# A change to a kernel

A Trainium2 kernel in Tile for eight cores. Each change is traced through the code before it is run; then its result is given, and at the end why.

## The inputs

From the reference program:

~~~python
kernel_name = 'mk_perceiver_d1_seqx_r2_09b28c'
~~~

The reference program's inputs, by name, type and shape, before any split over the cores:

~~~text
x: bfloat16 [8, 128, 512]
ctx_1024: bfloat16 [8, 2048, 512]
L0_xattn_Wq: bfloat16 [512, 512]
L0_xattn_Wk: bfloat16 [512, 512]
L0_xattn_Wv: bfloat16 [512, 512]
L0_xattn_Wo: bfloat16 [512, 512]
L0_xattn_bo: bfloat16 [512]
L0_attn_wq: bfloat16 [512, 1024]
L0_attn_wk_down: bfloat16 [512, 64]
L0_attn_wv_down: bfloat16 [512, 64]
L0_attn_wk_up: bfloat16 [32, 128]
L0_attn_wv_up: bfloat16 [32, 128]
L0_attn_wo: bfloat16 [1024, 512]
L0_ffn_Wg: bfloat16 [512, 8]
L0_ffn_Wu: bfloat16 [8, 512, 1024]
L0_ffn_Wd: bfloat16 [8, 1024, 512]
L0_ffn_W1: bfloat16 [512, 1024]
L0_ffn_W2: bfloat16 [1024, 512]
~~~

## The kernel

This version passes the check below.

~~~python
from concourse import mybir
import concourse.bass as bass
from concourse import masks
AF = mybir.ActivationFunctionType
ALU = mybir.AluOpType
AX = mybir.AxisListType
BF = mybir.dt.bfloat16
F32 = mybir.dt.float32
RANK = ("core_a", "core_b", "hbm")
def input_shard_spec():
    return {"x": (RANK, None, None), "ctx_1024": (RANK, None, None)}
def kernel(tc, ins, outs):
    nc = tc.nc
    out = outs[0]
    from contextlib import ExitStack
    with ExitStack() as es:
        cst = es.enter_context(tc.tile_pool(name="cst", bufs=1))
        wts = es.enter_context(tc.tile_pool(name="wts", bufs=1))
        wk = es.enter_context(tc.tile_pool(name="wk", bufs=2))
        pm = es.enter_context(tc.psum_pool(name="pm", bufs=2))
        ps = es.enter_context(tc.psum_pool(name="ps", bufs=4))
        pa = es.enter_context(tc.psum_pool(name="pa", bufs=1))
        x_bf = cst.tile([128, 512], BF, name="x_bf")
        nc.sync.dma_start(out=x_bf[:], in_=ins["x"].rearrange("o n d -> (o n) d"))
        def wload(name, key, k, n, eng=nc.sync, src=None):
            t = wts.tile([128, k, n], BF, name=name)
            s = ins[key][:, :] if src is None else src
            eng.dma_start(out=t[:], in_=s.rearrange("(k p) n -> p k n", p=128))
            return t
        exp_ = es.enter_context(tc.tile_pool(name="exp_", bufs=10))
        big = tc.tile_pool(name="big", bufs=1)
        bigp = big.__enter__()
        ctx = ins["ctx_1024"]
        ctxT = [None] * 4
        def load_ctx(c, parts=1):
            ctxT[c] = bigp.tile([128, 4, 512], BF, name="ctxT", bufs=4)
            w = 512 // parts
            for i in range(parts):
                nc.sync.dma_start_transpose(out=ctxT[c][:, :, i * w:(i + 1) * w],
                                            in_=ctx[0, c * 512 + i * w:c * 512 + (i + 1) * w, :])
        def wbig(name, key, eng):
            t = bigp.tile([128, 4, 512], BF, name=name)
            eng.dma_start(out=t[:], in_=ins[key].rearrange("(k p) n -> p k n", p=128))
            return t
        wk_t = wbig("wk_t", "L0_xattn_Wk", nc.scalar)
        load_ctx(0)
        wv_t = wbig("wv_t", "L0_xattn_Wv", nc.scalar)
        wq_t = wbig("wq_t", "L0_xattn_Wq", nc.scalar)
        for c in range(1, 4):
            load_ctx(c)
        seq = [("L0_ffn_W1", None, 4), ("L0_ffn_W2", None, 8)]
        for e in range(8):
            seq += [("L0_ffn_Wu", e, 4), ("L0_ffn_Wd", e, 8)]
        ffw = []
        def load_ffn(pool, tag, cnt):
            for _ in range(cnt):
                key, e, k = seq[len(ffw)]
                t = pool.tile([128, k, 4096 // k], BF, name=tag)
                src = ins[key][:, :] if e is None else ins[key][e]
                nc.sync.dma_start(out=t[:], in_=src.rearrange("(k p) n -> p k n", p=128))
                ffw.append(t)
        wo_t = wload("wo_t", "L0_xattn_Wo", 4, 512)
        bo_t = cst.tile([128, 512], BF, name="bo_t")
        nc.sync.dma_start(out=bo_t[0:1, :], in_=ins["L0_xattn_bo"].rearrange("(o d) -> o d", o=1))
        awq_t = wload("awq_t", "L0_attn_wq", 4, 1024)
        dn_t = wts.tile([128, 4, 128], BF, name="dn_t")
        nc.sync.dma_start(out=dn_t[:, :, 0:64], in_=ins["L0_attn_wk_down"].rearrange("(k p) n -> p k n", p=128))
        nc.sync.dma_start(out=dn_t[:, :, 64:128], in_=ins["L0_attn_wv_down"].rearrange("(k p) n -> p k n", p=128))
        kup = wts.tile([128, 2, 128], BF, name="kup")
        vup = wts.tile([128, 2, 128], BF, name="vup")
        nc.gpsimd.memset(kup[:], 0.0)
        nc.gpsimd.memset(vup[:], 0.0)
        for g in range(2):
            nc.sync.dma_start(out=kup[g * 32:(g + 1) * 32, g, :], in_=ins["L0_attn_wk_up"][:, :])
            nc.sync.dma_start(out=vup[64 + g * 32:64 + (g + 1) * 32, g, :], in_=ins["L0_attn_wv_up"][:, :])
        awo_t = wload("awo_t", "L0_attn_wo", 8, 512)
        wg_t = wload("wg_t", "L0_ffn_Wg", 4, 8)
        load_ffn(exp_, "fw", 10)
        ident = cst.tile([128, 128], BF, name="ident")
        masks.make_identity(nc, ident[:])
        cmask = cst.tile([128, 4, 128], BF, name="cmask")
        nc.gpsimd.memset(cmask[:], 0.0)
        nc.gpsimd.affine_select(out=cmask[:], in_=cmask[:], pattern=[[0, 4], [1, 128]],
                                compare_op=ALU.is_ge, fill=-30000.0, base=0, channel_multiplier=-1)
        nc.scalar.preload_act_table_set("natural_log_exp_and_others")
        zw = cst.tile([128, 512], BF, name="zw")
        nc.vector.memset(zw[:], 0.0)
        eps = cst.tile([128, 1], F32, name="eps")
        nc.vector.memset(eps[:], 1e-5)
        ones = cst.tile([128, 128], BF, name="ones")
        nc.vector.memset(ones[:], 1.0)
        wz = pm.tile([128, 512], F32, name="mm")
        def warm(dst, rhs, n=1):
            for _ in range(n):
                nc.tensor.matmul(dst, zw[:, 0:128], rhs, start=True, stop=True, skip_group_check=True)
        warm(wz[:], zw[:], 12)
        def layernorm(src, name):
            st = wk.tile([128, 6], F32, name="ln_st")
            nc.vector.bn_stats(st[:], src)
            mv = wk.tile([128, 2], F32, name="ln_mv")
            nc.vector.bn_aggr(mv[:], st[:])
            lv = wk.tile([128, 1], F32, name="ln_lv")
            nc.scalar.activation(lv[:], mv[:, 1:2], AF.Ln, bias=eps[:])
            rs = wk.tile([128, 1], F32, name="ln_rs")
            nc.scalar.activation(rs[:], lv[:], AF.Exp, scale=-0.5)
            o = cst.tile([128, 512], BF, name=name)
            for i in range(2):
                sl = slice(i * 256, (i + 1) * 256)
                nc.vector.tensor_scalar(out=o[:, sl], in0=src[:, sl], scalar1=mv[:, 0:1], scalar2=rs[:],
                                        op0=ALU.subtract, op1=ALU.mult)
            return o
        def transposed(src, n, name):
            o = cst.tile([128, n, 128], BF, name=name)
            t = pm.tile([128, n, 128], BF, name="mm")
            h = n // 2
            for k in range(n):
                nc.tensor.transpose(t[:, k, :], src[:, k * 128:(k + 1) * 128], ident[:])
                if k == h - 1:
                    nc.scalar.copy(o[:, 0:h], t[:, 0:h])
            nc.vector.tensor_copy(o[:, h:], t[:, h:])
            return o
        qbd = cst.tile([128, 4, 256], BF, name="qbd")
        nc.gpsimd.memset(qbd[:], 0.0)
        xln = layernorm(x_bf[:], "xln")
        def qproj():
            xlnT = transposed(xln, 4, "xlnT")
            qp = pm.tile([128, 4, 128], F32, name="mm")
            for j in range(4):
                for k in range(4):
                    nc.tensor.matmul(qp[:, j, :], wq_t[:, k, j * 128:(j + 1) * 128], xlnT[:, k, :],
                                     start=(k == 0), stop=(k == 3))
            nc.vector.tensor_copy(qbd[0:64, :, 0:128], qp[0:64])
            nc.vector.tensor_copy(qbd[64:128, :, 128:256], qp[64:128])
        oacc = [pa.tile([128, 4, 65], F32, name=f"oacc{i}") for i in range(2)]
        for c in range(4):
            KT = bigp.tile([128, 4, 512], BF, name="KT", bufs=2)
            va = bigp.tile([128, 4, 8, 65], BF, name="va", bufs=2)
            nc.gpsimd.memset(va[:, :, :, 64:65], 1.0)
            for j in range(4):
                kp = pm.tile([128, 512], F32, name="mm")
                for k in range(4):
                    nc.tensor.matmul(kp[:], wk_t[:, k, j * 128:(j + 1) * 128], ctxT[c][:, k, :],
                                     start=(k == 0), stop=(k == 3))
                nc.vector.tensor_copy(KT[:, j, :], kp[:])
            for u in range(4):
                vp = pm.tile([128, 8, 64], F32, name="mm")
                for k in range(4):
                    nc.tensor.matmul(vp[:], ctxT[c][:, k, u * 128:(u + 1) * 128], wv_t[:, k, :],
                                     start=(k == 0), stop=(k == 3))
                if u % 2 == 0:
                    nc.scalar.copy(va[:, u, :, 0:64], vp[:])
                else:
                    nc.vector.tensor_copy(va[:, u, :, 0:64], vp[:])
            if c == 0:
                qproj()
            for u in range(4):
                m = c * 4 + u
                pt = wk.tile([128, 8, 128], BF, name="pt", bufs=3)
                for i in range(2):
                    sp = ps.tile([128, 512], F32, name="sp")
                    for jj in range(2):
                        j = i * 2 + jj
                        nc.tensor.matmul(sp[:, jj * 256:(jj + 1) * 256], KT[:, j, u * 128:(u + 1) * 128], qbd[:, j, :],
                                         start=True, stop=True)
                    nc.scalar.activation(pt[:, i * 4:(i + 1) * 4, :], sp[:].rearrange("p (h n) -> p h n", h=4),
                                         AF.Exp, scale=0.125)
                for h in range(8):
                    nc.tensor.matmul(oacc[h // 4][:, h % 4, :], pt[:, h, :], va[:, u, h, :],
                                     start=(m == 0 and h % 4 == 0), stop=(m == 15), skip_group_check=True)
        big.__exit__(None, None, None)
        late = es.enter_context(tc.tile_pool(name="late", bufs=5, reuse_waits="tile"))
        load_ffn(late, "fl", 5)
        rs = wk.tile([128, 8, 1], F32, name="rs")
        on = cst.tile([128, 8, 64], BF, name="on")
        for i in range(2):
            hs = slice(i * 4, i * 4 + 4)
            nc.vector.reciprocal(rs[:, hs, :], oacc[i][:, :, 64:65])
            nv = 4 if i == 0 else 2
            nc.vector.tensor_tensor(out=on[:, i * 4:i * 4 + nv, :], in0=oacc[i][:, 0:nv, 0:64],
                                    in1=rs[:, i * 4:i * 4 + nv, :].broadcast_to([128, nv, 64]), op=ALU.mult)
            for h in range(nv, 4):
                nc.scalar.activation(on[:, i * 4 + h, :], oacc[i][:, h, 0:64], AF.Copy, scale=rs[:, i * 4 + h, :])
        wz = pm.tile([128, 512], F32, name="mm")
        warm(wz[:], zw[:], 4)
        res = pa.tile([128, 512], F32, name="oacc0")
        nc.tensor.matmul(res[:], ident[:], x_bf[:], start=True, stop=False, skip_group_check=True)
        nc.tensor.matmul(res[:], ones[0:1, :], bo_t[0:1, :], start=False, stop=False, skip_group_check=True)
        wz = pa.tile([128, 512], F32, name="oacc1")
        oT = transposed(on[:].rearrange("p h d -> p (h d)"), 4, "oT")
        for k in range(4):
            nc.tensor.matmul(res[:], oT[:, k, :], wo_t[:, k, :], start=False, stop=(k == 3), skip_group_check=True)
        oTf = oT[:].rearrange("p a b -> p (a b)")
        warm(wz[:], oTf, 5)
        spm = []
        for g in range(2):
            sp = ps.tile([128, 4, 128], F32, name="sp")
            nc.tensor.matmul(sp[:], ident[:], cmask[:], start=True, stop=False, skip_group_check=True)
            spm.append(sp)
        x1n = layernorm(res[:], "x1n")
        x1T = transposed(x1n, 4, "x1T")
        lat = pm.tile([128, 128], F32, name="mm")
        for k in range(4):
            nc.tensor.matmul(lat[:], dn_t[:, k, :], x1T[:, k, :], start=(k == 0), stop=(k == 3))
        latT = cst.tile([128, 128], BF, name="latT")
        nc.vector.tensor_copy(latT[:], lat[:])
        q2 = cst.tile([128, 8, 128], BF, name="q2")
        kvs = cst.tile([128, 4, 128], BF, name="kvs")
        for g in range(2):
            qq = ps.tile([128, 4, 128], F32, name="sp")
            for hh in range(4):
                h = g * 4 + hh
                for k in range(4):
                    nc.tensor.matmul(qq[:, hh, :], awq_t[:, k, h * 128:(h + 1) * 128], x1T[:, k, :],
                                     start=(k == 0), stop=(k == 3))
            if g == 0:
                kv = pm.tile([128, 4, 128], F32, name="mm")
                for g2 in range(2):
                    nc.tensor.matmul(kv[:, g2, :], kup[:, g2, :], latT[:], start=True, stop=True)
                nc.tensor.matmul(kv[:, 2:4, :], latT[:], vup[:], start=True, stop=True)
                nc.scalar.copy(q2[:, 0:4, :], qq[:])
                nc.vector.tensor_copy(kvs[:], kv[:])
            else:
                nc.scalar.copy(q2[:, 4:6, :], qq[:, 0:2, :])
                nc.vector.tensor_copy(q2[:, 6:8, :], qq[:, 2:4, :])
        sm = pm.tile([128, 8, 1], F32, name="mm")
        yn = cst.tile([128, 8, 128], BF, name="yn")
        yT = cst.tile([128, 8, 128], BF, name="yT")
        r2 = cst.tile([128, 8, 1], F32, name="r2")
        p2s = []
        for g in range(2):
            sp = spm[g]
            hs = slice(g * 4, g * 4 + 4)
            nc.tensor.matmul(sp[:], kvs[:, g, :], q2[:, hs, :], start=False, stop=True, skip_group_check=True)
            p2 = wk.tile([128, 4, 128], BF, name="p2")
            nc.scalar.activation(p2[:], sp[:], AF.Exp, scale=float(128 ** -0.5))
            p2s.append(p2)
        warm(wz[:], q2[:, 4:8, :], 4)
        yps = []
        for g in range(2):
            p2 = p2s[g]
            hs = slice(g * 4, g * 4 + 4)
            yp = ps.tile([128, 4, 128], F32, name="sp")
            for hh in range(4):
                nc.tensor.matmul(sm[:, g * 4 + hh, :], p2[:, hh, :], ones[:, 0:1], start=True, stop=True)
            for hh in range(4):
                nc.tensor.matmul(yp[:, hh, :], p2[:, hh, :], kvs[:, 2 + g, :], start=True, stop=True)
            yps.append(yp)
            nc.vector.reciprocal(r2[:, hs, :], sm[:, hs, :])
            nc.vector.tensor_tensor(out=yn[:, g * 4:g * 4 + 2, :], in0=yp[:, 0:2, :],
                                    in1=r2[:, g * 4:g * 4 + 2, :].broadcast_to([128, 2, 128]), op=ALU.mult)
            for hh in range(2, 4):
                nc.scalar.activation(yn[:, g * 4 + hh, :], yp[:, hh, :], AF.Copy, scale=r2[:, g * 4 + hh, :])
        warm(wz[:], p2s[1][:], 4)
        for g in range(2):
            hs = slice(g * 4, g * 4 + 4)
            t = pm.tile([128, 4, 128], BF, name="mm")
            for hh in range(4):
                nc.tensor.transpose(t[:, hh, :], yn[:, g * 4 + hh, :], ident[:])
            if g == 0:
                nc.scalar.copy(yT[:, hs, :], t[:])
            else:
                nc.vector.tensor_copy(yT[:, hs, :], t[:])
            for k in range(g * 4, g * 4 + 4):
                nc.tensor.matmul(res[:], yT[:, k, :], awo_t[:, k, :], start=False, stop=(k == 7), skip_group_check=True)
        warm(wz[:], yT[:, 4:8, :], 6)
        x2n = layernorm(res[:], "x2n")
        x2T = transposed(x2n, 4, "x2T")
        lg = pm.tile([128, 8], F32, name="mm")
        for k in range(4):
            nc.tensor.matmul(lg[:], x2T[:, k, :], wg_t[:, k, :], start=(k == 0), stop=(k == 3))
        lgs = wk.tile([128, 8], F32, name="lgs")
        nc.vector.tensor_copy(lgs[:], lg[:])
        mx = wk.tile([128, 8], F32, name="mx")
        nc.vector.max(out=mx[:], in_=lgs[:])
        nm = wk.tile([128, 1], F32, name="nm")
        nc.vector.tensor_scalar_mul(nm[:], mx[:, 0:1], -1.0)
        ex = wk.tile([128, 8], F32, name="ex")
        nc.scalar.activation(ex[:], lgs[:], AF.Exp, bias=nm[:])
        mk = wk.tile([128, 8], F32, name="mk")
        nc.vector.tensor_scalar(out=mk[:], in0=lgs[:], scalar1=mx[:, 1:2], scalar2=None, op0=ALU.is_ge)
        ds = wk.tile([128, 1], F32, name="ds")
        cw = wk.tile([128, 8], F32, name="cw")
        nc.vector.scalar_tensor_tensor(out=cw[:], in0=ex[:], scalar=1.0, in1=mk[:], op0=ALU.mult, op1=ALU.mult,
                                       accum_out=ds[:])
        nc.vector.reciprocal(ds[:], ds[:])
        nc.vector.tensor_scalar(out=cw[:], in0=cw[:], scalar1=ds[:], scalar2=None, op0=ALU.mult)
        acc = cst.tile([128, 512], F32, name="x2c")
        nc.vector.tensor_copy(acc[:], res[:])
        for e in range(-1, 8):
            if len(ffw) < 18 and e >= 0:
                load_ffn(exp_, "fw", min(2, 18 - len(ffw)))
            u_t, d_t = ffw[2 * e + 2], ffw[2 * e + 3]
            hT = wk.tile([128, 8, 128], BF, name="hT")
            for i in range(2):
                hp = ps.tile([128, 4, 128], F32, name="sp")
                for ff in range(4):
                    f = i * 4 + ff
                    for k in range(4):
                        nc.tensor.matmul(hp[:, ff, :], u_t[:, k, f * 128:(f + 1) * 128], x2T[:, k, :],
                                         start=(k == 0), stop=(k == 3))
                nc.scalar.activation(hT[:, i * 4:(i + 1) * 4, :], hp[:], AF.Gelu)
            yp = pm.tile([128, 512], F32, name="mm")
            for f in range(8):
                nc.tensor.matmul(yp[:], hT[:, f, :], d_t[:, f, :], start=(f == 0), stop=(f == 7))
            nacc = wk.tile([128, 512], F32 if e < 7 else BF, name="nacc" if e < 7 else "fin")
            sc = 1.0 if e < 0 else cw[:, e:e + 1]
            nc.vector.scalar_tensor_tensor(out=nacc[:], in0=yp[:], scalar=sc, in1=acc[:], op0=ALU.mult, op1=ALU.add)
            acc = nacc
        every = cst.tile([128, 8, 512], BF, name="every")
        with tc.collective(replica_groups=[list(range(8))], shared_outs=[every[:]], sems=1) as cc:
            (recv,) = cc.sems
            cc.remote_dma_broadcast_einops(every[:], acc[:], remote_sem=recv, repeat="R p f -> S p R f")
            cc.wait_inc(recv, 16, acquire=[every[:]])
        nc.sync.dma_start(out=out.rearrange("r p f -> p r f"), in_=every[:])
~~~

## The check

Each version is built for the chip and then run in the instruction-level simulator with its race detector on. The run must end, and the outputs must be finite and agree with the reference within bounds. A version can fail by a data race, a semaphore race, a deadlock, NaN or inf, wrong values, a read of memory that it has not written, or a refusal by the build. The simulator fills memory that was never written with NaN and refuses most reads of bytes that still belong to an earlier tile. Tile gives a tile its slot at its first write; tiles of one tag take their slots in the order in which the code first writes them, while other ready work may be reordered; a deadlock over slots is found when the kernel is built. The race detector takes semaphore waits and drains, with what follows from them, as order. Queue order serves between TensorE's matmuls and transposes, except in the row-tile case below; on another engine it does not order a compute instruction's write after an earlier compute instruction's read, whatever the distance. It also counts as data races, when nothing orders them, two engines on one PSUM bank and 32-partition quadrant, reads included; two matmuls from different row tiles of one tiling mode into one bank and quadrant; and two Pool instructions in which different Q7 cores both read or both write the same 16 partitions, the cores being counted from each operand's start partition. A wait on an engine's compute instruction covers its earlier compute instructions. Most reads of SBUF or PSUM bytes last written under another tensor's name are refused, padding included.

## Change 1, to the kernel above

~~~diff
--- before.py
+++ after.py
@@ -89,6 +89,13 @@
         nc.vector.memset(eps[:], 1e-5)
         ones = cst.tile([128, 128], BF, name="ones")
         nc.vector.memset(ones[:], 1.0)
+        iota = cst.tile([128, 256], F32, name="iota")
+        nc.gpsimd.iota(iota[:], pattern=[[1, 256]], base=0, channel_multiplier=0,
+                       allow_small_or_imprecise_dtypes=True)
+        tri = cst.tile([128, 128], BF, name="tri")
+        nc.gpsimd.memset(tri[:], 1.0)
+        nc.gpsimd.affine_select(out=tri[:], in_=tri[:], pattern=[[1, 128]],
+                                compare_op=ALU.is_gt, fill=0.0, base=0, channel_multiplier=-1)
         wz = pm.tile([128, 512], F32, name="mm")
         def warm(dst, rhs, n=1):
             for _ in range(n):
@@ -272,40 +279,118 @@
         nc.vector.tensor_copy(lgs[:], lg[:])
         mx = wk.tile([128, 8], F32, name="mx")
         nc.vector.max(out=mx[:], in_=lgs[:])
-        nm = wk.tile([128, 1], F32, name="nm")
-        nc.vector.tensor_scalar_mul(nm[:], mx[:, 0:1], -1.0)
-        ex = wk.tile([128, 8], F32, name="ex")
-        nc.scalar.activation(ex[:], lgs[:], AF.Exp, bias=nm[:])
-        mk = wk.tile([128, 8], F32, name="mk")
-        nc.vector.tensor_scalar(out=mk[:], in0=lgs[:], scalar1=mx[:, 1:2], scalar2=None, op0=ALU.is_ge)
-        ds = wk.tile([128, 1], F32, name="ds")
-        cw = wk.tile([128, 8], F32, name="cw")
-        nc.vector.scalar_tensor_tensor(out=cw[:], in0=ex[:], scalar=1.0, in1=mk[:], op0=ALU.mult, op1=ALU.mult,
-                                       accum_out=ds[:])
-        nc.vector.reciprocal(ds[:], ds[:])
-        nc.vector.tensor_scalar(out=cw[:], in0=cw[:], scalar1=ds[:], scalar2=None, op0=ALU.mult)
-        acc = cst.tile([128, 512], F32, name="x2c")
-        nc.vector.tensor_copy(acc[:], res[:])
+        mi = wk.tile([128, 8], mybir.dt.uint32, name="mi")
+        nc.vector.max_index(out=mi[:], in_max=mx[:], in_values=lgs[:])
+        mif = wk.tile([128, 2], F32, name="mif")
+        nc.vector.tensor_copy(mif[:], mi[:, 0:2])
+        mk1 = wk.tile([128, 8], BF, name="mk1")
+        nc.vector.tensor_scalar(out=mk1[:], in0=iota[:, 0:8], scalar1=mif[:, 0:1], scalar2=None, op0=ALU.is_equal)
+        mk = wk.tile([128, 8], BF, name="mk")
+        nc.vector.scalar_tensor_tensor(out=mk[:], in0=iota[:, 0:8], scalar=mif[:, 1:2], in1=mk1[:],
+                                       op0=ALU.is_equal, op1=ALU.add)
+        ct = pm.tile([128, 16], F32, name="mm")
+        nc.tensor.matmul(ct[0:1, 0:8], ones[:, 0:1], mk[:], start=True, stop=False, skip_group_check=True)
+        for e in range(7):
+            nc.tensor.matmul(ct[0:1, 9 + e:16], ones[:, 0:1], mk[:, e:e + 1].broadcast_to([128, 7 - e]),
+                             start=False, stop=(e == 6), skip_group_check=True)
+        dt_ = pm.tile([128, 8], F32, name="mm")
+        nc.tensor.matmul(dt_[:], tri[:], mk[:], start=True, stop=False, skip_group_check=True)
+        for e in range(7):
+            nc.tensor.matmul(dt_[:, e + 1:8], ones[:], mk[:, e:e + 1].broadcast_to([128, 7 - e]),
+                             start=False, stop=(e == 6), skip_group_check=True)
+        cti = wk.tile([1, 16], mybir.dt.int32, name="cti")
+        nc.vector.memset(cti[:], 0.0)
+        nc.vector.tensor_scalar(out=cti[0:1, 0:8], in0=ct[0:1, 0:8], scalar1=1.0, scalar2=None, op0=ALU.max)
+        nc.vector.tensor_scalar(out=cti[0:1, 9:16], in0=ct[0:1, 9:16], scalar1=256.0, scalar2=None, op0=ALU.min)
+        dst = wk.tile([128, 2], F32, name="dst")
+        junk = wk.tile([128, 8], F32, name="junk")
+        for i in range(2):
+            nc.vector.scalar_tensor_tensor(out=junk[:], in0=iota[:, 0:8], scalar=mif[:, i:i + 1], in1=dt_[:],
+                                           op0=ALU.is_equal, op1=ALU.mult, accum_out=dst[:, i:i + 1])
+        P1 = wk.tile([128, 256], BF, name="P1", bufs=1)
+        nc.vector.tensor_scalar(out=P1[:], in0=iota[:], scalar1=dst[:, 0:1], scalar2=None, op0=ALU.is_equal)
+        P = wk.tile([128, 256], BF, name="P", bufs=1)
+        nc.vector.scalar_tensor_tensor(out=P[:], in0=iota[:], scalar=dst[:, 1:2], in1=P1[:],
+                                       op0=ALU.is_equal, op1=ALU.add)
+        xcT = cst.tile([128, 4, 384], BF, name="xcT")
+        nc.gpsimd.memset(xcT[:, :, 256:384], 0.0)
+        for i in range(2):
+            xp = pm.tile([128, 2, 256], F32, name="mm")
+            for kk in range(2):
+                k = i * 2 + kk
+                nc.tensor.matmul(xp[:, kk, :], x2n[:, k * 128:(k + 1) * 128], P[:], start=True, stop=True)
+            if i == 0:
+                nc.scalar.copy(xcT[:, 0:2, 0:256], xp[:])
+            else:
+                nc.vector.tensor_copy(xcT[:, 2:4, 0:256], xp[:])
+        df = wk.tile([128, 1], F32, name="df")
+        nc.vector.tensor_tensor(out=df[:], in0=mx[:, 0:1], in1=mx[:, 1:2], op=ALU.subtract)
+        nc.scalar.activation(df[:], df[:], AF.Tanh, scale=0.5)
+        cw = wk.tile([128, 2], F32, name="cw")
+        nc.vector.tensor_scalar(out=cw[:, 0:1], in0=df[:], scalar1=0.5, scalar2=0.5, op0=ALU.mult, op1=ALU.add)
+        nc.vector.tensor_scalar(out=cw[:, 1:2], in0=df[:], scalar1=-0.5, scalar2=0.5, op0=ALU.mult, op1=ALU.add)
+        Pa = wk.tile([128, 256], BF, name="Pa", bufs=1)
+        nc.vector.tensor_scalar(out=Pa[:], in0=iota[:], scalar1=dst[:, 0:1], scalar2=cw[:, 0:1],
+                                op0=ALU.is_equal, op1=ALU.mult)
+        Pb = wk.tile([128, 256], BF, name="Pb", bufs=1)
+        nc.vector.tensor_scalar(out=Pb[:], in0=iota[:], scalar1=dst[:, 1:2], scalar2=cw[:, 1:2],
+                                op0=ALU.is_equal, op1=ALU.mult)
+        Pw = wk.tile([128, 256], BF, name="Pw", bufs=1)
+        nc.vector.tensor_tensor(out=Pw[:], in0=Pa[:], in1=Pb[:], op=ALU.add)
+        PwT = cst.tile([128, 2, 128], BF, name="PwT")
+        t = pm.tile([128, 2, 128], BF, name="mm")
+        for i in range(2):
+            nc.tensor.transpose(t[:, i, :], Pw[:, i * 128:(i + 1) * 128], ident[:])
+        nc.vector.tensor_copy(PwT[:], t[:])
+        ycT = cst.tile([128, 4, 384], BF, name="ycT")
+        n_r, o_v = [], []
+        for e in range(8):
+            n_r.append(nc.tensor.value_load(cti[0:1, e:e + 1], min_val=1, max_val=128))
+            o_v.append(nc.vector.value_load(cti[0:1, 8 + e:9 + e], min_val=0, max_val=256))
         for e in range(-1, 8):
             if len(ffw) < 18 and e >= 0:
                 load_ffn(exp_, "fw", min(2, 18 - len(ffw)))
             u_t, d_t = ffw[2 * e + 2], ffw[2 * e + 3]
             hT = wk.tile([128, 8, 128], BF, name="hT")
+            if e >= 0:
+                xe = wk.tile([128, 4, 128], BF, name="xe", bufs=3)
+                nc.vector.tensor_copy(xe[:], xcT[:, :, bass.ds(o_v[e], 128)])
+                sr = nc.tensor.shape_register(0)
+                nc.tensor.move_shape([sr], [[(1, n_r[e])]])
             for i in range(2):
                 hp = ps.tile([128, 4, 128], F32, name="sp")
                 for ff in range(4):
                     f = i * 4 + ff
                     for k in range(4):
-                        nc.tensor.matmul(hp[:, ff, :], u_t[:, k, f * 128:(f + 1) * 128], x2T[:, k, :],
-                                         start=(k == 0), stop=(k == 3))
+                        if e < 0:
+                            o_, r_ = hp[:, ff, :], x2T[:, k, :]
+                        else:
+                            o_ = hp[:, ff, :].shape_from_register(sr)
+                            r_ = xe[:, k, :].shape_from_register(sr)
+                        nc.tensor.matmul(o_, u_t[:, k, f * 128:(f + 1) * 128], r_, start=(k == 0), stop=(k == 3))
                 nc.scalar.activation(hT[:, i * 4:(i + 1) * 4, :], hp[:], AF.Gelu)
-            yp = pm.tile([128, 512], F32, name="mm")
-            for f in range(8):
-                nc.tensor.matmul(yp[:], hT[:, f, :], d_t[:, f, :], start=(f == 0), stop=(f == 7))
-            nacc = wk.tile([128, 512], F32 if e < 7 else BF, name="nacc" if e < 7 else "fin")
-            sc = 1.0 if e < 0 else cw[:, e:e + 1]
-            nc.vector.scalar_tensor_tensor(out=nacc[:], in0=yp[:], scalar=sc, in1=acc[:], op0=ALU.mult, op1=ALU.add)
-            acc = nacc
+            if e < 0:
+                for f in range(8):
+                    nc.tensor.matmul(res[:], hT[:, f, :], d_t[:, f, :], start=False, stop=False, skip_group_check=True)
+            else:
+                yp = pm.tile([128, 4, 128], F32, name="mm")
+                for j in range(4):
+                    for f in range(8):
+                        nc.tensor.matmul(yp[:, j, :].shape_from_register(sr), d_t[:, f, j * 128:(j + 1) * 128],
+                                         hT[:, f, :].shape_from_register(sr), start=(f == 0), stop=(f == 7))
+                nc.vector.tensor_copy(ycT[:, :, bass.ds(o_v[e], 128)], yp[:])
+        for b in range(2):
+            t = ps.tile([128, 4, 128], BF, name="sp")
+            for j in range(4):
+                nc.tensor.transpose(t[:, j, :], ycT[:, j, b * 128:(b + 1) * 128], ident[:])
+            yc = wk.tile([128, 512], BF, name="yc")
+            if b == 0:
+                nc.vector.tensor_copy(yc[:], t[:].rearrange("p a b -> p (a b)"))
+            else:
+                nc.scalar.copy(yc[:], t[:].rearrange("p a b -> p (a b)"))
+            nc.tensor.matmul(res[:], PwT[:, b, :], yc[:], start=False, stop=(b == 1), skip_group_check=True)
+        acc = wk.tile([128, 512], BF, name="fin")
+        nc.scalar.copy(acc[:], res[:])
         every = cst.tile([128, 8, 512], BF, name="every")
         with tc.collective(replica_groups=[list(range(8))], shared_outs=[every[:]], sems=1) as cc:
             (recv,) = cc.sems
~~~

### Trace

1. Hunks in order.
 - Constants: `iota` [128,256] F32, and `tri` [128,128] BF, both built on Pool in `cst`.
 - Router: the softmax over eight columns goes. `max_index`, the one-hot `mk1`, `mk` with ones at both choices, counts `ct`, ranks `dt_` (tag "mm"), `cti` int32 and `dst` come in.
 - Gather: `P1`, `P`, `xcT` [128,4,384], through `xp` (tag "mm").
 - Weights: `df`, `cw`, `Pa`, `Pb`, `Pw`, `PwT`. Registers `n_r` on TensorE and `o_v` on VectorE.
 - Expert loop: `xe`, a shape register `sr`, matmuls of `n_r[e]` columns into `hp` ("sp") and `yp` ("mm"), and a copy into `ycT` at offset `o_v[e]`. The shared expert accumulates into `res`.
 - Tail: transposes of `ycT`, scatter through `PwT` into `res`, then `fin`. The old `x2c` and `nacc` go.

2. Constants. `affine_select` keeps 1.0 where i - p > 0, so `tri[p,i]` is 1 for i > p. As `lhsT` it counts tokens before i, as a rank needs. Pool touches only SBUF here, and both tiles are written over their whole extent.

3. Counts. `ct[0:1, 0:8]` has start=True, which clears the bits of the bank's quadrant. Then e=0 writes columns 9..15 (width 7), e=3 writes 12..15 (width 4), e=6 writes 15 (width 1). Is the missing start on columns 9..15 harmful? Their bits are clear, so the first write overwrites and later ones add, as the Trainium skill states under PSUM. Column 8 is never written, and the reads are `0:8` and `9:16`. `cti` column 8 comes from the memset, giving offset 0 for e=0. Column 9 holds expert 0's count, the offset of expert 1. This closes.

4. Ranks. `dt_` takes the `tri` product over all 8 columns with start=True, then adds expert totals to columns e+1..7. `dst` selects the entry at each token's two experts. 128 tokens times 2 choices fill slots 0..255 once each. 0/1 values in BF and sums in F32 are exact.

5. Gather. `xp` [128,2,256] F32 is 2048 bytes, one bank. `xcT` columns 0:256 come from the two evacuations and 256:384 from the memset. The window `bass.ds(o_v[e], 128)` ends at most at 256+128=384, so `xe` reads only written bytes, within bounds.

6. Weights. Two-way softmax equals 0.5 + 0.5·tanh(d/2) for the first choice, which `cw` computes; the second has the opposite sign. `Pw` is transposed into a BF PSUM tile with whole unit-step pairs. Values agree.

7. Space, in bytes per partition.
 - `cst`: 30528 retained and 7936 new, 38464.
 - `wts`: 22592. `exp_`: 10×8192=81920.
 - `big`: three weights 12288, `ctxT` 16384, `KT` 8192, `va` 8320, 45184. `late` needs 40960 in that place.
 - `wk`: `pt` 6144, `p2` 2048, `hT` 4096, `fin` 2048, `xe` 3072, five P tiles 2560, `yc` 2048, 22016; small tiles about 1100.
 - Sum about 211300, against 208 KiB = 212992. It fits, by about 1.7 KB, on the approximate usable size. PSUM stays at 2+4+2=8 banks.

8. Shared expert, e=-1. `hp` is written in all four 128-column groups by full matmuls and read whole. Its output goes to `res` with start=False, where earlier writes left the bits set, so it adds. `layernorm(res[:])` and these writes touch one tile, so Tile orders them.

9. Routed expert, e=0. `n_r[0]` is loaded from `cti[0:1, 0:1]`, the number of tokens that chose expert 0. The eight counts sum to 256, averaging 32; at most two could be 128. `move_shape([sr], [[(1, n_r[e])]])` sets that count, and `hp[:, ff, :].shape_from_register(sr)` makes each matmul write columns 0..n-1 of its 128-column group. With n=32, columns 32..127 of every group receive nothing.

10. Then `nc.scalar.activation(hT[:, i * 4:(i + 1) * 4, :], hp[:], AF.Gelu)` reads all 4×128 columns. Does anything write the other 96 per group under this `hp`? There is no memset of `hp`, and start=True clears bits over the bank, not data. Tag "sp" has 4 slots, used before by `spm`, `qq`, attention's `yp` and the e=-1 `hp`. The remaining columns therefore hold an earlier tile's bytes. The check refuses such a read.

11. Could the stale columns be legitimate because they never reach the result? Numerically yes: the second matmuls read `hT[:, f, :].shape_from_register(sr)`, only n columns, and later windows of `ycT` overwrite the rest. The covered span is 0..255, since each offset advances by at most 128 and expert 7 ends at 256. That saves the values, not the read itself.

12. The second place is alike: `yp` takes n columns per group, and `nc.vector.tensor_copy(ycT[:, :, bass.ds(o_v[e], 128)], yp[:])` reads all 512. The "mm" slot holds an older tile's bytes in the gaps. This comes after step 10's read. The middle trip e=4 and the last, e=7, repeat both.

13. Tail. `ycT` columns 0:256 are written before the transposes by Tile's dependencies. Stationary `PwT[:, b, :]` is slots by tokens, `yc` is slots by width, and the last matmul adds to `res`. `fin` is BF, and the broadcast has the same operand shape as before. The printed lines do not show how the builder treats TensorE shape registers.

14. Weighing. Routing arithmetic, bounds and space close, the last narrowly. The first fault met is the full `hp[:]` Gelu read after a partial write, on every schedule, whenever an expert has fewer than 128 tokens, which is unavoidable for at least six of eight. The forecast is a refused read of another tile's data. The remaining doubt is whether the builder accepts the shape-register matmul, and how that write is tracked.

Verdict before the run: it reads memory that it has not written, or goes out of bounds (chance of passing: 17 in 100).

### Result

The version read memory that it had not written, or went out of bounds.

~~~text
concourse.bass_interp.WorkerFailure: Worker process crashed during simulation: 1 (exit code 1), 2 (exit code 1), 3 (exit code 1), 4 (exit code 1), 5 (exit code 1), 6 (exit code 1), 7 (exit code 1), 8 (exit code 1)
Worker 1 raised RuntimeError: Attempt to read data for psum tensor sp_1213 (id: 95) accessed memory that's potentially conflicting with
- sp_864 (line 249, id: 82)
(The other workers' errors are in this exception's `raised`, and on stderr.)
~~~

## Trying a fix

Step 10 found this fault: sp_1213 is a routed `hp` read whole by the Gelu, and sp_864 is attention's `yp`, allocated at line 249, whose bytes fill the unwritten columns. Step 12's `yp` has the same gap. A VectorE memset supplies the missing columns and keeps the register-sized matmuls.

~~~diff
--- before.py
+++ after.py
@@ -360,4 +360,6 @@
             for i in range(2):
                 hp = ps.tile([128, 4, 128], F32, name="sp")
+                if e >= 0:
+                    nc.vector.memset(hp[:], 0.0)
                 for ff in range(4):
                     f = i * 4 + ff
@@ -375,4 +377,5 @@
             else:
                 yp = pm.tile([128, 4, 128], F32, name="mm")
+                nc.vector.memset(yp[:], 0.0)
                 for j in range(4):
                     for f in range(8):
~~~

Each memset writes all 512 fp32 columns of its bank before the matmuls overwrite n of every 128, so both whole reads find their own finite bytes. Slots and space totals are unchanged, and the first writes keep their order in the code. The risk is a fault hidden until now: the one shape register reused by eight experts, dependencies on register-sized operands, or the dynamic windows of `ycT`. That leaves a pass likelier than not. Chance of passing: 69 in 100.

The patched version passed the check.

The run confirms that filling both tiles is enough for the simulator; the patched version was not run on a chip. No run left out the `yp` memset alone, so its need rests on the code. The patch fills the gaps and keeps the register-sized matmuls, but no value that reaches the output depends on the zeros, so it only satisfies the check. Each routed expert's matmuls into `hp` and `yp` must now wait for a VectorE write. The printed code shows no third place.

## Why change 1 failed

The check's own rule decides: most reads of bytes last written under another tensor's name are refused, the Gelu's read of `hp[:]` among them, whatever becomes of the values. Before the change full-width matmuls filled every `hp` and `yp` under its own name, so the whole reads were covered.

On a chip the gaps would be old finite values. The second matmuls take only n columns of `hT`, and later windows overwrite the gaps of `ycT` inside 0..255, so by the code only the checker objects.

The trace in hindsight. The forecast was right. Steps 9 and 10 decided it, and step 11 holds in finding that the values survive. The space total, recounted, is near 211300 against about 208 KiB. Step 12's second read stands in the failing version but was not reached past the first error; in the patched version the `yp` memset fills the tile first. The open doubt of steps 13 and 14 is settled for the simulator: the shape-register matmuls were built, and the message shows that the columns outside the runtime count stay with the earlier tile. The pass of the patched version also shows that the reused shape register and the dynamic windows of `ycT` hold in this check. Step 10 named four possible owners; the message picks attention's `yp`.

To carry over. When a matmul into a rotating PSUM tile is cut to a runtime column count, check that each reader of that tile is cut to the same count, or that whatever it reads beyond the count was written under the tile's own name first.
